# A change to a kernel

A Trainium2 kernel in raw Bass. Each change is traced through the code before it is run; then its result is given, and at the end why.

## The inputs

From the reference program:

~~~python
kernel_name = 'mk_decoder_preln_d2_seqx_r8_1dfb91'
~~~

The reference program's inputs, by name, type and shape:

~~~text
x: float32 [8, 128, 128]
ctx_1024: float32 [8, 128, 128]
mask_Bx1xSxS2_ik1: int32 [8, 1, 128, 128]
L0_attn_W_in: float32 [128, 128]
L0_attn_W_val: float32 [128, 128]
L0_attn_W_q: float32 [128, 128]
L0_attn_W_mix: float32 [4, 128]
L0_attn_W_rout: float32 [128, 128]
L0_attn_W_up: float32 [128, 128]
L0_attn_W_gate: float32 [128, 128]
L0_attn_W_down: float32 [128, 128]
L0_attn_logit_decay: float32 [4, 32]
L0_attn_initial_state: float32 [4, 32]
L0_xattn_Wq: float32 [128, 128]
L0_xattn_bq: float32 [128]
L0_xattn_Wk: float32 [128, 128]
L0_xattn_bk: float32 [128]
L0_xattn_Wv: float32 [128, 128]
L0_xattn_bv: float32 [128]
L0_xattn_Wo: float32 [128, 128]
L0_xattn_bo: float32 [128]
L0_ffn_router_w: float32 [16, 128]
L0_ffn_bias: float32 [16]
L0_ffn_gate_w: float32 [16, 128, 128]
L0_ffn_up_w: float32 [16, 128, 128]
L0_ffn_down_w: float32 [16, 128, 128]
L0_ffn_sh_gate_w: float32 [128, 256]
L0_ffn_sh_up_w: float32 [128, 256]
L0_ffn_sh_down_w: float32 [256, 128]
L1_attn_lt_w_in: float32 [384, 128]
L1_attn_lt_b_in: float32 [384]
L1_attn_lt_w_out: float32 [128, 128]
L1_attn_lt_b_out: float32 [128]
L1_attn_st_w_in: float32 [384, 128]
L1_attn_st_b_in: float32 [384]
L1_attn_st_w_out: float32 [128, 128]
L1_attn_st_b_out: float32 [128]
L1_attn_protos: float32 [8, 128]
L1_attn_fus_w: float32 [128, 256]
L1_attn_fus_b: float32 [128]
L1_ffn_centroids: float32 [8, 128]
L1_ffn_W1: float32 [8, 128, 512]
L1_ffn_b1: float32 [8, 512]
L1_ffn_W2: float32 [8, 512, 128]
L1_ffn_b2: float32 [8, 128]
~~~

## The kernel

This version passes the check below. Parts that the changes do not touch are left out, as marked.

~~~python
from contextlib import ExitStack
import concourse.bass as bass
from concourse import mybir
F32 = mybir.dt.float32
F16 = mybir.dt.float16
BF16 = mybir.dt.bfloat16
I32 = mybir.dt.int32
ALU = mybir.AluOpType
ACT = mybir.ActivationFunctionType
X = mybir.AxisListType.X
B, S, D = 8, 128, 128
H, HD = 16, 8
# ... lines 13 to 21 left out
E0, E0ALL = 16, 18
E1, FC1 = 8, 4
HALF = 4
DEPTH = 3
# ... lines 26 to 28 left out
class Pair:
    def __init__(self, kind, i, n, norm):
        self.kind, self.i, self.n, self.norm = kind, i, n, norm
def one(ap):
    return ap.rearrange("p a n -> p (a n)")
def program(nc, A, out):
    ctx = ExitStack()
    with ctx:
# ... lines 37 to 45 left out
        xnT = sb("xnT", [128, 2 * S])
# ... lines 47 to 126 left out
        comb = sb("comb", [128, E0ALL, B])
# ... lines 128 to 146 left out
        bk4, bk5, bk6, bk7 = (pb(f"bk{n}", 512) for n in (4, 5, 6, 7))
        bk7h = bk7[:, :].bitcast(F16)
        bank_a, bank_b = sc[0][:, 0:512], sc[0][:, 512:1024]
        bank_c, bank_d = sc[1][:, 0:512], sc[1][:, 512:1024]
        GATE = (bank_a, bank_b, bk6[:, :])
        UP = (bank_c, bank_d, bk7[:, :])
        AV, SUMS = bk6[:, 0:128], bk6[:, 128:256]
# ... lines 154 to 167 left out
        qk_ps, v_ps, rope_m, rope_rd, qkv_sb, v_sb = (
            sem(n) for n in ("qk_ps", "v_ps", "rope_m", "rope_rd", "qkv_sb", "v_sb"))
        u_hi, u_lo, u_stack_ps, u_qkT, u_s, u_max, u_mhi, u_m, u_qm_ps, u_qmT = (
            sem("u_" + n) for n in ("hi", "lo", "stack_ps", "qkT", "s", "max", "mhi", "m", "qm_ps", "qmT"))
        u_st, u_exp, u_vpad, u_av, u_rsum, u_norm = (
            sem("u_" + n) for n in ("st", "exp", "vpad", "av", "rsum", "norm"))
# ... lines 174 to 177 left out
                             "d_short_ps", "d_lx", "d_short", "d_shT_ps", "d_shT", "e_mask", "e_q", "e_any"))
        r_ps, r_low, r_exp, r_gates, gT_ps, gT_sb, b2_ps, chained = (
            sem(n) for n in ("r_ps", "r_low", "r_exp", "r_gates", "gT_ps", "gT_sb", "b2_ps", "chained"))
        x_hi, x_lo = sem("x_hi"), sem("x_lo")
        c_whi, c_wlo, c_gu, c_silu, c_act, c_ghi, c_glo, c_y, c_acc = (
            sem("c_" + n) for n in ("whi", "wlo", "gu", "silu", "act", "ghi", "glo", "y", "acc"))
        f_whi, f_wlo, f_h, f_gelu, f_hi_d, f_hi_a, f_lo, f_y, f_acc = (
            sem("f_" + n) for n in ("whi", "wlo", "h", "gelu", "hi_d", "hi_a", "lo", "y", "acc"))
        XN_B, XN_C, XN_D, XN_F = 8, 16, 24, 40
        XT_B, XT_C, XT_D, XT_F = 2, 6, 8, 12
        LN_B, LN_C, LN_D, LN_F = 2, 6, 8, 16
        X_HI = {LN_C: 0, LN_F: 2}
        XN_OF = {LN_C: XN_C, LN_F: XN_F}
        XT_OF = {LN_C: XT_C, LN_F: XT_F}
        UNITS_D = 8
        KIND = {"cross": 0, "long": 0, "segment": 1, "given": 2}
        OUT_B = 4
        OUT_D = 6
        def cross(i):
            return Pair("cross", i, 2 * i, i)
        def long(j):
            return Pair("long", j, UNITS_D + 4 * j, j)
        def segment(j):
            return Pair("segment", j, UNITS_D + 2 + 4 * j, None)
        def given(j):
            return Pair("given", j, UNITS_D + 2 * B + 2 * j, B // 2 + j)
# ... lines 204 to 212 stand in the diff
            if p.kind == "given":
                return xn[:, slot_of(p) + s, :], ctx_tok[:, p.i % 2, s, :], ctx_tok[:, p.i % 2, s, :]
            return qkv[:, s, 0:D], qkv[:, s, D:2 * D], qkv[:, s, 2 * D:]
        def attention_b(stage):
            n = B // 2
            for t in range(n + 2):
                stage(cross(t) if t < n else None, cross(t - 1) if 0 <= t - 1 < n else None,
                      cross(t - 2) if t >= 2 else None, nxt=cross(t + 1) if t + 1 < n else None,
                      ahead=LN_C if t == n else None, last=LN_C if t == n + 1 else None)
        def attention_de(stage):
            n = B // 2
            order = [pair(j) for j in range(n) for pair in (long, segment)] + [given(j) for j in range(n)]
            count = len(order)
            at = lambda t: order[t] if 0 <= t < count else None
            for t in range(count + 2):
                r, p, q, done = at(t), at(t - 1), at(t - 2), at(t - 3)
                nxt = at(t + 1)
                stage(r, p, q, nxt=nxt if nxt and nxt.kind != "segment" else None,
                      late=done if done and done.kind == "segment" else None,
                      ahead=LN_F if t == count else None, last=LN_F if t == count + 1 else None)
        B_QK, B_V, B_O = 0, 512, 640
        B_LT, B_ST, B_STO, B_FUS = 768, 1152, 1536, 1664
        def seq(b):
            return one(x_all[:, bass.ds(b, 1), :]) if not isinstance(b, int) else x_all[:, b, :]
        block = ctx.enter_context(nc.Block())
        @block.sync
        def _(sp):
# ... lines 240 to 258 left out
            with sp.Fori(1, E0ALL // DEPTH) as p:
# ... lines 260 to 285 left out
        def _(pool):
# ... lines 287 to 302 left out
            pool.memset(comb[:, 0:E0ALL - E0, :], 1.0)
# ... lines 304 to 315 left out
            def weights_low(e, slot):
                pool.wait_ge(c_whi, e + 1)
                pool.tensor_tensor(w0_lo[:, slot, :], w0[:, slot, :], w0_hi[:, slot, :], ALU.subtract)\
                    .then_inc(c_wlo, 1)
# ... lines 320 to 324 left out
            def copy_values(p, s):
                n = p.n + s
                _, _, v = parts(p, s)
                if p.kind == "cross":
                    pool.wait_ge(v_sb, n + 1)
                elif p.kind == "given":
# ... lines 331 to 338 left out
            def split_high(p, s):
# ... lines 340 to 345 left out
                if p.kind == "cross":
                    pool.wait_ge(rope_m, n + 1)
                elif p.kind == "given":
                    pool.wait_ge(ld_ctx[p.i % 2], 16 * (p.i // 2) + 16)
                    pool.wait_ge(xn_done, XN_D + 2 * p.norm + s + 1)
                else:
                    pool.wait_ge(qkv_sb, n + 1 - UNITS_D)
                if n >= 2:
                    back = 2 if p.kind == "cross" or p.kind == "given" and p.i or n < UNITS_D + 2 else 4
# ... lines 355 to 373 left out
            def stage(r, p, q, nxt=None, late=None, ahead=None, last=None):
# ... lines 375 to 383 left out
                if ahead:
                    rsqrt(ahead, 4, at=4)
                if ahead == LN_F:
                    weights1_low(0, 0)
                    weights1_low(1, 1)
                if nxt:
                    at = slot_of(nxt)
                    rsqrt((LN_B if nxt.kind == "cross" else LN_D) + nxt.norm, 2, at=at)
                    if nxt.kind == "given":
                        pool.wait_ge(e_any, 3 * nxt.i + 3)
                        pool.tensor_tensor(rstd_any[:, at:at + 2], rstd[:, at:at + 2], mask_any[:, :, 1], ALU.mult)\
                            .then_inc(e_q, 1)
                if r:
                    split_high(r, 1)
                    split_low(r, 1)
                if r and r.kind == "cross" and r.i:
                    weights_low(r.i - 1, r.i - 1)
            rsqrt(LN_B, 2)
            attention_b(stage)
            def gated_low(n, k):
                pool.wait_ge(c_ghi, n + 1)
                pool.tensor_tensor(gated_lo[:, k % DEPTH, :], gated[:, k % DEPTH, :], gated_hi[:, k % DEPTH, :],
                                   ALU.subtract).then_inc(c_glo, 1)
            rsqrt(LN_C + 1, 4)
            for k in range(2 * DEPTH):
                if k == 4:
                    weights_low(DEPTH, 0)
                gated_low(k, k)
            with pool.Fori(1, E0ALL // DEPTH - 1) as p:
                for k in range(2 * DEPTH):
                    if k % 2 == 0:
# ... lines 415 to 422 stand in the diff
            rsqrt(LN_F + 1, 4)
            weights1_low(2, 0)
            with pool.Fori(1, E1 // 2 - 1) as p:
                for k in range(2):
                    weights1_low(2 * p + k + 1, (k + 1) % 2)
            weights1_low(E1 - 1, 1)
        @block.scalar
        def _(act):
            def evac_xT(dst, src, count):
                act.wait_ge(xnT_ps, count)
                act.activation(dst, src, ACT.Copy).then_inc(xnT_sb, 1)
            def evac_parts(ffn, h):
                t, bank = slice(h * 512, (h + 1) * 512), (bk5, bk4)[h][:, :]
                evac_xT(xnT_all[:, t], bank, XT_OF[ffn] + h + 1)
                act.activation(xT_hi[:, t], bank, ACT.Copy).then_inc(x_hi, 1)
            evac_xT(xnT_all[:, 0:512], bk4[:, :], 1)
            evac_xT(xnT_all[:, 512:1024], bk5[:, :], 2)
            act.wait_ge(a_sub, 1)
            act.activation(mix_e[:, :, :], mix_e[:, :, :], ACT.Exp).then_inc(a_exp, 1)
            act.wait_ge(ld_wa, 32)
            act.activation(decay[:, :], decay_in[:, 0:1], ACT.Sigmoid)
            for h in range(2):
                act.wait_ge(a_proj, h + 1)
                act.activation(wg[:, h * 512:(h + 1) * 512], (bank_a, bank_b)[h], ACT.Sigmoid).then_inc(a_sig, 1)
            for k, (dst, banks) in enumerate(((cand, (bank_c, bank_d)), (local_gate, (bk4[:, :], bk5[:, :])))):
                for h in range(2):
                    act.wait_ge(a_proj, 3 + 2 * k + h)
# ... lines 450 to 454 left out
            def weights_high(e, count, slot):
                act.wait_ge(ld_w0[slot], 16 * count)
                if not (isinstance(e, int) and e < DEPTH):
                    act.wait_ge(c_y, 2 * e - 4 if not isinstance(e, int) else
                                1 + max(n for n in range(2 * E0ALL) if place(n)[0] == e - DEPTH))
                act.activation(w0_hi[:, slot, :], w0[:, slot, :], ACT.Copy).then_inc(c_whi, 1)
            def weights1_high(e, count, slot):
                act.wait_ge(ld_w1[slot], 16 * count)
                if not (isinstance(e, int) and e < 2):
                    act.wait_ge(f_y, 2 * e - 2)
                act.activation(w1_hi[:, slot, :], w1[:, slot, 0:1024], ACT.Copy).then_inc(f_whi, 1)
            def exp(n, half):
                act.wait_ge(u_st, 2 * n + 2 - half)
                act.activation(probs[:, n % 2, half, :], sc[half][:, :], ACT.Exp, scale=HD ** -0.5).then_inc(u_exp, 1)
            def values_in(r, s):
                if r.n >= 2:
                    act.wait_ge(u_vpad, r.n - 1 + s)
                act.wait_ge(v_ps, r.n + s + 1)
                act.activation(qkv[:, s, 2 * D:], bk6[:, 384:512], ACT.Copy).then_inc(v_sb, 1)
            def inputs(r, s):
                act.wait_ge(u_vpad, r.n - 1 + s)
                act.wait_ge(qk_ps, r.n + s + 1)
                act.activation(qkv[:, s, :], bk5[:, 0:384], ACT.Copy).then_inc(qkv_sb, 1)
            def stacks(n, s):
                act.wait_ge(u_stack_ps, n + 1)
                act.activation(qkT[:, s, :, :].rearrange("p a b -> p (a b)"), bk7h, ACT.Copy).then_inc(u_qkT, 1)
            def stacks_m(n, s):
                act.wait_ge(u_qm_ps, n + 1)
                act.activation(qmT[:, s, :, :].rearrange("p a b -> p (a b)"), bk7h[:, 0:512], ACT.Copy)\
                   .then_inc(u_qmT, 1)
            def stage(r, p, q, nxt=None, late=None, ahead=None, last=None):
# ... lines 486 to 492 stand in the diff
                    values_in(r, 0)
                if late:
                    act.wait_ge(d_shT_ps, late.i + 1)
                    act.activation(shortT[:, :, :].rearrange("p s t -> p (s t)"), bk4[:, 0:256], ACT.Copy)\
                       .then_inc(d_shT, 1)
                if p:
                    stacks(p.n + 1, 1)
                if r and r.kind in ("long", "segment"):
                    inputs(r, 0)
                if p:
                    stacks_m(p.n, 0)
                    exp(p.n, 1)
                    exp(p.n, 0)
                if r:
                    if r.kind == "cross" and p:
                        values_in(r, 1)
                    stacks(r.n, 0)
                    if r.kind == "cross" and not p:
                        values_in(r, 1)
                    if r.kind in ("long", "segment"):
                        inputs(r, 1)
                if q and q.kind == "segment":
                    act.wait_ge(d_short_ps, q.i + 1)
                    act.activation(longT[:, :, :].rearrange("p s t -> p (s t)"), bk4[:, 0:256], ACT.Identity,
                                   bias=lt_bo[:, 0:1]).then_inc(d_long, 1)
                if p:
                    stacks_m(p.n + 1, 1)
                if r and r.kind == "cross" and r.i:
                    weights_high(r.i - 1, 1, r.i - 1)
                if ahead:
                    evac_parts(ahead, 0)
                if ahead == LN_F:
                    weights1_high(0, 1, 0)
                    weights1_high(1, 1, 1)
            attention_b(stage)
            evac_parts(LN_C, 1)
            act.wait_ge(r_low, 1)
            act.activation(sg[:, :, :], sg[:, :, :], ACT.Exp, scale=-1.0).then_inc(r_exp, 1)
            def silu(n, k):
                act.wait_ge(c_gu, n + 1)
                act.activation(silu_h[:, k % DEPTH, :], GATE[k % DEPTH], ACT.Silu).then_inc(c_silu, 1)
            def gated_high(n, k):
                act.wait_ge(c_act, n + 1)
                act.activation(gated_hi[:, k % DEPTH, :], gated[:, k % DEPTH, :], ACT.Copy).then_inc(c_ghi, 1)
            for k in range(2 * DEPTH):
                silu(k, k)
                if k == 4:
                    weights_high(DEPTH, 2, 0)
                gated_high(k, k)
            with act.Fori(1, E0ALL // DEPTH - 1) as p:
                for k in range(2 * DEPTH):
                    silu(2 * DEPTH * p + k, k)
                    if k % 2 == 0:
                        weights_high(DEPTH * p + k // 2 + 1, p + 1 + (k // 2 + 1) // DEPTH, (k // 2 + 1) % DEPTH)
# ... lines 547 to 554 stand in the diff
            act.wait_ge(r_low, 2)
            act.activation(sg[:, :, 0:E1], sg[:, :, 0:E1], ACT.Exp, scale=-1.0)\
               .then_inc(r_exp, 1)
            def gelu(n, k):
                for fc in range(FC1):
                    act.wait_ge(f_h, 4 * n + fc + 1)
                    act.activation(hid[:, k % 2, fc, :], (bank_a, bank_b, bank_c, bank_d)[fc], ACT.Gelu,
                                   bias=w1[:, k // 2, 1024 + fc:1025 + fc]).then_inc(f_gelu, 1)
            def hidden_high(n, k):
                for fc in range(2, FC1):
                    act.wait_ge(f_gelu, 4 * n + fc + 1)
                    act.activation(hid_hi[:, k % 2, fc, :], hid[:, k % 2, fc, :], ACT.Copy).then_inc(f_hi_a, 1)
            for k in range(4):
                if k == 3:
                    weights1_high(2, 2, 0)
                gelu(k, k)
                hidden_high(k, k)
                if k == 2:
                    for h in range(2):
                        act.wait_ge(gT_ps, h + 1)
                        act.activation(gatesT[:, h * 512:(h + 1) * 512], (bk6, bk7)[h][0:E1, :], ACT.Copy)\
                           .then_inc(gT_sb, 1)
            with act.Fori(1, E1 // 2 - 1) as p:
                for k in range(4):
                    if k % 2 == 1:
                        weights1_high(2 * p + k // 2 + 1, p + 1 + k // 2, (k // 2 + 1) % 2)
                    gelu(4 * p + k, k)
# ... lines 582 to 588 left out
        def _(pe):
            def transposes(dst, first, count, at=0):
                for k in range(count):
                    pe.wait_ge(xn_done, first + k + 1)
                    mm = pe.transpose(dst[:, k * 128:(k + 1) * 128], xn[:, at + k, :], ident[:, :])
                mm.then_inc(xnT_ps, 1)
# ... lines 595 to 598 left out
            transposes(bk5[:, :], 4, 4, at=4)
# ... lines 600 to 603 left out
            for b in range(B):
                mm = pe.matmul(bk6[:, NS * b:NS * b + NS], xnT_all[:, b * S:(b + 1) * S], wa[:, 7 * D:],
# ... lines 606 to 610 left out
            for k, (bank, name) in enumerate(((bank_a, "in"), (bank_b, "in"), (bank_c, "val"), (bank_d, "val"),
                                              (bk4[:, :], "gate"), (bk5[:, :], "gate"))):
                project(bank, name, k % 2)
            pe.wait_ge(a_mix, 1)
            for b in range(B):
                mm = pe.transpose((bk6, bk7)[b // HALF][:, b % HALF * 128:b % HALF * 128 + 128],
                                  mix_rep[:, b, :], ident[:, :])
            mm.then_inc(a_mixT, 1)
            for h in range(2):
# ... lines 620 to 622 left out
                project((bank_c, bank_d)[h], "up", h)
# ... lines 624 to 686 left out
            def numerators(n, s, r):
# ... lines 688 to 690 left out
                if r and r.kind == "cross":
# ... lines 692 to 699 left out
            def sums(n, s):
                for i in FROM_LAST:
                    for g in range(G):
                        c = slice((i % 2 * G + g) * 128, (i % 2 * G + g + 1) * 128)
                        mm = pe.matmul(SUMS[32 * g:32 * g + 32, :], ones_pad[:, 32 * i:32 * i + 32],
                                       probs[:, s, i // 2, c], start=i == J - 1, stop=i == 0)
                mm.then_inc(u_av, 1)
            def read_out(h):
                pe.wait_ge(a_silu, 3 + h)
                pe.wait_ge(a_upg, h + 1)
                pe.wait_ge(a_read, h + 1)
                for b in range(HALF):
                    t = slice(h * 512 + b * 128, h * 512 + b * 128 + 128)
                    dst = (bk4, sc[0])[h][:, b * 128:(b + 1) * 128]
                    pe.matmul(dst, states[:, t], W["rout"], start=True, stop=False)
                    mm = pe.matmul(dst, local_gate[:, t], W["down"], start=False, stop=True)
                mm.then_inc(a_out, 1)
            def keep_busy(bank, count):
                for _ in range(count):
                    pe.matmul(bank.rearrange("p (g q) -> p g q", g=G), ident_h[:, :],
                              ident_h[:, :].unsqueeze(1).to_broadcast([128, G, S]), start=True, stop=True)
            def normed(r):
                if r.kind == "cross":
                    if r.i:
                        pe.wait_ge(rope_rd, r.n)
                    transposes(bk5[:, 0:256], XN_B + r.n, 2)
# ... lines 726 to 732 stand in the diff
                    pe.wait_ge(xnT_sb, XT_B + r.i + 1)
                    if s == 1:
                        pe.wait_ge(rope_rd, r.n + 1)
                    context = ctxT[:, r.i % 2, s, :]
                    add_bias(bk5[:, :], B_QK, 512)
                    out_q = bk5[:, :].rearrange("p (a b c) -> p a b c", a=2, b=2)
                    for k, lhs in enumerate((xnT[:, s * S:(s + 1) * S], context)):
                        mm = pe.matmul(out_q[:, :, k, :], lhs,
                                       wb[:, 2 * k * D:2 * (k + 1) * D].rearrange("p (a c) -> p a c", a=2),
                                       start=False, stop=True, skip_group_check=True)
                    mm.then_inc(qk_ps, 1)
                    if s == 1:
                        pe.wait_ge(v_sb, r.n + 1)
                    if q:
                        pe.wait_ge(u_norm, q.n + 1 + s)
                    add_bias(bk6[:, 384:512], B_V, 128)
                    pe.matmul(bk6[:, 384:512], context, wb[:, 4 * D:5 * D], start=False, stop=True,
                              skip_group_check=True).then_inc(v_ps, 1)
                elif r.kind in ("long", "segment"):
                    at, bias = (0, B_LT) if r.kind == "long" else (3, B_ST)
# ... lines 753 to 762 stand in the diff
                            pe.wait_ge(x_done, OUT_D + r.i - 1)
                        for k in range(2):
                            mm = pe.matmul(bk4[:, 384 + 8 * k:392 + 8 * k], xnT[:, k * S:(k + 1) * S], wd[:, 10 * D:],
                                           start=True, stop=True)
                        mm.then_inc(d_seg_ps, 1)
            def segments(r):
                pe.wait_ge(d_onehot, r.i + 1)
                for s in range(2):
                    mm = pe.matmul(bk4[:, 400 + 8 * s:408 + 8 * s], ones_f[:, :], onehot[:, s, :],
                                   start=True, stop=True)
                mm.then_inc(d_cnt_ps, 1)
            def outputs(q):
                pe.wait_ge(u_norm, q.n + 2)
                if q.kind == "given":
                    pe.wait_ge(x_done, OUT_D + B // 2)
                    if q.i:
                        pe.wait_ge(x_end, q.i)
                    for s in range(2):
                        mm = pe.transpose(bk4[:, 256 + 128 * s:384 + 128 * s], aoT[:, 2, s, :], ident[:, :])
                    mm.then_inc(given_ps, 1)
                if q.kind == "cross":
                    pe.wait_ge(x_done, 2 + q.i)
                    for s in range(2):
                        dst = bk4[:, 256 + 128 * s:384 + 128 * s]
                        add_bias(dst, B_O, 128)
                        mm = pe.matmul(dst, aoT[:, 0, s, :], wb[:, 5 * D:], start=False, stop=True,
# ... lines 789 to 792 left out
                pe.wait_ge(x_done, OUT_D + late.i)
                if r.kind == "segment":
                    pe.wait_ge(d_lx, 9 * r.i + 6)
                pe.matmul(bk4[:, 0:256], wd[:, 6 * D:7 * D], aoT[:, 0, :, :].rearrange("p s t -> p (s t)"),
                          start=True, stop=True)
                for s in range(2):
                    dst = bk4[:, 256 + 128 * s:384 + 128 * s]
                    add_bias(dst, B_STO, 128)
                    mm = pe.matmul(dst, aoT[:, 1, s, :], wd[:, 7 * D:8 * D], start=False, stop=True,
                                   skip_group_check=True)
                mm.then_inc(d_short_ps, 1)
            def late_transposes(late):
                pe.wait_ge(d_short, late.i + 1)
                pe.wait_ge(d_long, late.i + 1)
                for s in range(2):
                    mm = pe.transpose(bk4[:, 128 * s:128 * s + 128], short[:, s, :], ident[:, :])
                mm.then_inc(d_shT_ps, 1)
            def late_fusion(late):
                pe.wait_ge(d_shT, late.i + 1)
                for s in range(2):
                    dst = bk4[:, 256 + 128 * s:384 + 128 * s]
                    add_bias(dst, B_FUS, 128)
                    pe.matmul(dst, longT[:, s, :], wd[:, 8 * D:9 * D], start=False, stop=False,
                              skip_group_check=True)
                    mm = pe.matmul(dst, shortT[:, s, :], wd[:, 9 * D:10 * D], start=False, stop=True,
                                   skip_group_check=True)
                mm.then_inc(o_ps, 1)
# ... lines 820 to 825 stand in the diff
                    stack_T(p, 1)
                if r and r.kind == "long" and not p:
                    keep_busy(bank_d, 7)
                if r and r.kind in ("cross", "long"):
                    normed(r)
                if r and not p:
                    keep_busy(bank_d, 2)
                if late:
# ... lines 834 to 839 stand in the diff
                    inputs(r, 0, q)
                    if r.kind == "segment":
                        segments(r)
                if q:
                    numerators(q.n + 1, 1, r)
                if p:
# ... lines 846 to 856 stand in the diff
                if r and r.kind == "long" and not p:
                    keep_busy(bank_d, 10)
                if r:
                    stack_T(r, 0)
                if p:
                    scores_T(p, 0, 0, True)
                    scores(p, 1, 1)
                if r:
                    inputs(r, 1, q)
                if q and q.kind == "segment":
                    late_projections(q, r)
                elif q and q.kind != "long":
                    outputs(q)
                if p:
                    numerators(p.n, 0, r)
                    stack_maxima(p, 1, r)
                    sums(p.n, 0)
                if ahead:
                    transposes(bk5[:, :], XN_OF[ahead], 4, at=4)
            read_out(0)
            pe.wait_ge(ready, 4)
            pe.wait_ge(made, 2)
            pe.wait_ge(ld_wb, 7 * 16)
            pe.wait_ge(a_silu, 4)
            keep_busy(bk5[:, :], 18)
            attention_b(stage)
            def logits(ffn, h, weights, width):
                pe.wait_ge(xnT_sb, XT_OF[ffn] + h + 1)
                for b in range(HALF * h, HALF * (h + 1)):
                    mm = pe.matmul(bk6[:, width * b:width * (b + 1)], xnT_all[:, b * S:(b + 1) * S], weights,
# ... lines 887 to 890 left out
                slot, h = k // 2 % DEPTH, k % 2
                if isinstance(n, int):
                    e, h = place(n)
                    slot = e % DEPTH
                if h == 0:
                    pe.wait_ge(c_wlo, e + 1)
                t = slice(h * 512, (h + 1) * 512)
                for bank, c in ((GATE[k % DEPTH], slice(0, 128)), (UP[k % DEPTH], slice(128, 256))):
                    pe.matmul(bank, w0_hi[:, slot, c], xT_hi[:, t], start=True, stop=False)
                    pe.matmul(bank, w0_lo[:, slot, c], xT_hi[:, t], start=False, stop=False)
                    mm = pe.matmul(bank, w0_hi[:, slot, c], xT_lo[:, t], start=False, stop=True)
                mm.then_inc(c_gu, 1)
            def down(n, k):
                slot = place(n)[0] % DEPTH if isinstance(n, int) else k // 2 % DEPTH
                pe.wait_ge(c_ghi, n + 1)
                pe.wait_ge(c_glo, n + 1)
                if not (isinstance(n, int) and n < 2):
                    pe.wait_ge(c_acc, n - 1)
                for b in range(HALF):
                    t = slice(b * 128, (b + 1) * 128)
                    dst, g_hi, g_lo = (bk4, bk5)[k % 2][:, t], gated_hi[:, k % DEPTH, t], gated_lo[:, k % DEPTH, t]
                    pe.matmul(dst, g_hi, w0_hi[:, slot, 256:384], start=True, stop=False)
                    pe.matmul(dst, g_hi, w0_lo[:, slot, 256:384], start=False, stop=False)
                    mm = pe.matmul(dst, g_lo, w0_hi[:, slot, 256:384], start=False, stop=True)
                mm.then_inc(c_y, 1)
            pe.wait_ge(u_norm, UNITS_D)
            logits(LN_C, 0, r_w[:, 0:E0], E0)
# ... lines 918 to 923 stand in the diff
            pe.wait_ge(r_low, 1)
            gate_up(0, 2, 2)
            for k in range(2 * DEPTH):
                down(k, k)
                gate_up((k + 3) // 2, k + 3, (k + 3) % (2 * DEPTH))
            with pe.Fori(1, E0ALL // DEPTH - 1) as p:
                for k in range(2 * DEPTH):
                    down(2 * DEPTH * p + k, k)
                    gate_up(DEPTH * p + (k + 3) // 2, 2 * DEPTH * p + k + 3, (k + 3) % (2 * DEPTH))
            last = 2 * E0ALL - 2 * DEPTH
            for k in range(2 * DEPTH):
                down(last + k, k)
                if k < DEPTH:
                    gate_up((last + k + 3) // 2, last + k + 3, k + 3)
            attention_de(stage)
            def hidden(e, n, k):
                slot, h = k // 2, k % 2
                if h == 0:
                    pe.wait_ge(f_wlo, e + 1)
                t = slice(h * 512, (h + 1) * 512)
                for fc in range(FC1):
                    if not (isinstance(n, int) and n == 0):
                        pe.wait_ge(f_gelu, 4 * n - 3 + fc)
                    bank, c = (bank_a, bank_b, bank_c, bank_d)[fc], slice(fc * 128, (fc + 1) * 128)
                    pe.matmul(bank, w1_hi[:, slot, c], xT_hi[:, t], start=True, stop=False)
                    pe.matmul(bank, w1_lo[:, slot, c], xT_hi[:, t], start=False, stop=False)
                    pe.matmul(bank, w1_hi[:, slot, c], xT_lo[:, t], start=False, stop=True).then_inc(f_h, 1)
            def mixed(n, k, first):
                slot, h = k // 2, k % 2
                pe.wait_ge(f_hi_d, 2 * n + 2)
                pe.wait_ge(f_hi_a, 2 * n + 2)
                if not first:
                    pe.wait_ge(f_acc, n - 1)
                for b in range(HALF):
                    t = slice(b * 128, (b + 1) * 128)
                    dst = (bk4, bk5)[h][:, t]
                    for fc in range(FC1):
                        c = slice(512 + fc * 128, 512 + (fc + 1) * 128)
                        pe.matmul(dst, hid_hi[:, h, fc, t], w1_hi[:, slot, c], start=b == 0 and fc == 0, stop=False,
                                  skip_group_check=True)
                        pe.matmul(dst, hid_hi[:, h, fc, t], w1_lo[:, slot, c], start=False, stop=False,
                                  skip_group_check=True)
                for fp in range(2):
                    pe.wait_ge(f_lo, 2 * n + fp + 1)
                    for b in range(HALF):
                        t = slice(b * 128, (b + 1) * 128)
                        for fc in (2 * fp, 2 * fp + 1):
                            c = slice(512 + fc * 128, 512 + (fc + 1) * 128)
                            mm = pe.matmul((bk4, bk5)[h][:, t], hid_lo[:, h, fc, t], w1_hi[:, slot, c], start=False,
                                           stop=fc == FC1 - 1, skip_group_check=True)
                mm.then_inc(f_y, 1)
            pe.wait_ge(u_norm, UNITS_D + 24)
# ... lines 976 to 981 stand in the diff
            for k in range(4):
                hidden((k + 1) // 2, k + 1, (k + 1) % 4)
                mixed(k, k, k < 2)
                if k == 1:
                    pe.wait_ge(r_gates, 1)
                    for b in range(B):
                        mm = pe.transpose((bk6, bk7)[b // HALF][0:E1, b % HALF * 128:b % HALF * 128 + 128],
                                          gates1[:, b, :], ident[:, :])
                        if b % HALF == HALF - 1:
                            mm.then_inc(gT_ps, 1)
                    for h in range(2):
                        pe.wait_ge(gT_sb, h + 1)
                        for b in range(HALF):
                            t = h * 512 + b * 128
                            mm = pe.matmul((bk6, bk7)[h][:, b * 128:(b + 1) * 128], gatesT[:, t:t + 128], b2_sb[:, :],
                                           start=True, stop=True)
                        mm.then_inc(b2_ps, 1)
            with pe.Fori(1, E1 // 2 - 1) as p:
                for k in range(4):
                    hidden(2 * p + (k + 1) // 2, 4 * p + k + 1, (k + 1) % 4)
                    mixed(4 * p + k, k, False)
            last = 2 * E1 - 4
            for k in range(4):
                if k < 3:
                    hidden(E1 - 2 + (k + 1) // 2, last + k + 1, k + 1)
                mixed(last + k, k, False)
        @block.vector
        def _(dve):
            def norm_stats(first, count, group, at=0, early=0):
                dve.sem_inc(wait_held, 1)
                for k in range(early, count):
                    op = dve.bn_stats(stats[:, at + k, :], seq(first + k))
                op.then_inc(ln_stats, 1)
                dve.wait_ge(ln_stats, 2 * group + 1)
                dve.sem_inc(wait_held, 1)
                for k in range(count):
                    op = dve.bn_aggr(mv[:, at + k, :], stats[:, at + k, :])
                op.then_inc(ln_stats, 1)
# ... lines 1020 to 1023 left out
            def norm_apply(first, count, group, at=0, scale=rstd):
                dve.wait_ge(ln_step, LN_STEPS * group + LN_STEPS)
                for k in range(count):
                    dve.tensor_scalar(xn[:, at + k, :], seq(first + k), mv[:, at + k, 0:1],
                                      scale[:, at + k:at + k + 1], ALU.subtract, ALU.mult).then_inc(xn_done, 1)
            dve.wait_ge(ld_x, 16)
            norm_stats(0, 4, 0)
            norm_stats(4, 4, 1, at=4)
            norm_apply(0, 4, 0)
            norm_apply(4, 4, 1, at=4)
            mix = bk6[:, 0:B * NS].rearrange("p (b n) -> p b n", b=B)
# ... lines 1035 to 1069 left out
            def read(h):
# ... lines 1071 to 1075 left out
                dve.tensor_tensor(local_gate[:, t], (bank_c, bank_d)[h], local_gate[:, t], ALU.mult).then_inc(a_upg, 1)
# ... lines 1077 to 1080 left out
                dve.tensor_tensor(states[:, t], (bk6, bk7)[h][:, :], wg[:, t], ALU.mult).then_inc(a_read, 1)
# ... lines 1082 to 1091 left out
            norm_stats(0, 2, LN_B)
            read(1)
            norm_apply(0, 2, LN_B)
# ... lines 1095 to 1108 left out
            def normalise(q, s):
# ... lines 1110 to 1112 left out
                if s == 0 and q.i:
                    free = {"cross": (o_ps, q.i), "long": (d_short_ps, q.i), "segment": (d_short_ps, q.i),
# ... lines 1115 to 1118 left out
            def rotate(p, s):
# ... lines 1120 to 1123 left out
                dve.tensor_tensor(rope_c[:, s, :], bk5[:, 0:256], rope[:, 0:256], ALU.mult)
                dve.tensor_tensor(rope_s[:, s, :], bk5[:, 256:512], rope[:, 256:512], ALU.mult).then_inc(rope_rd, 1)
# ... lines 1126 to 1185 left out
            def outputs(q):
                at = bk4[:, 256:512].rearrange("p (s d) -> p s d", s=2)
                if q.kind == "cross":
                    dve.wait_ge(o_ps, q.i + 1)
                    dve.tensor_tensor(both(q.i), at, both(q.i), ALU.add).then_inc(x_done, 1)
                elif q.kind == "given":
                    dve.wait_ge(given_ps, q.i + 1)
                    dve.tensor_tensor(both(q.i), at, both(q.i), ALU.add).then_inc(x_end, 1)
                elif q.kind == "segment":
# ... lines 1195 to 1202 left out
            def low_part(ffn, h):
                t = slice(h * 512, (h + 1) * 512)
                dve.wait_ge(x_hi, X_HI[ffn] + h + 1)
# ... lines 1206 to 1208 left out
            def stage(r, p, q, nxt=None, late=None, ahead=None, last=None):
# ... lines 1210 to 1215 left out
                if r and r.kind == "cross":
                    rotate(r, 0)
                if r and r.kind == "cross" and not p:
# ... lines 1219 to 1222 left out
                if ahead:
                    if ahead == LN_C:
# ... lines 1225 to 1227 left out
                    norm_stats(0, 4, ahead, at=4)
                if last:
                    low_part(last, 0)
# ... lines 1231 to 1238 left out
                if ahead:
                    norm_apply(0, 4, ahead, at=4)
                if nxt:
# ... lines 1242 to 1247 left out
                    norm_stats(2 * nxt.i, 2, (LN_B if nxt.kind == "cross" else LN_D) + nxt.norm, at=slot_of(nxt))
                elif r and r.kind == "given":
                    inputs_given(r)
                if r and r.kind == "cross":
                    rotate(r, 1)
                if r and r.kind == "long":
# ... lines 1254 to 1260 left out
                if nxt:
# ... lines 1262 to 1267 left out
                    norm_apply(2 * nxt.i, 2, (LN_B if nxt.kind == "cross" else LN_D) + nxt.norm, at=at, scale=scale)
                if q and q.kind in ("cross", "given"):
                    outputs(q)
                if last:
                    if last == LN_C:
# ... lines 1273 to 1281 left out
            norm_stats(4, 4, LN_C + 1, early=2)
            norm_apply(4, 4, LN_C + 1)
# ... lines 1284 to 1302 left out
            def add_experts(y, done, weights, e, n, k, h, before):
# ... lines 1304 to 1306 left out
                for b in range(HALF):
                    bb = HALF * h + b
                    w = weights[:, e, bb:bb + 1] if isinstance(e, int) else one(weights[:, bass.ds(e, 1), bb:bb + 1])
                    op = dve.scalar_tensor_tensor(x_all[:, bb, :], (bk4, bk5)[k % 2][:, b * 128:(b + 1) * 128], w,
# ... lines 1311 to 1341 left out
            def route_weights():
                top(4, ranked, left, E0)
                link(dve.tensor_tensor(sg[:, :, :], sg[:, :, :], picked[:, :, :], ALU.mult))
                link(dve.tensor_reduce(wsum[:, :], sg[:, :, :], X, ALU.add))
                link(dve.tensor_scalar(wsum[:, :], wsum[:, :], 1e-20, None, ALU.add))
                link(dve.reciprocal(wsum[:, :], wsum[:, :]))
                link(dve.scalar_tensor_tensor(comb[:, E0ALL - E0:, :].rearrange("p e b -> p b e"), sg[:, :, :], 2.5,
                                              wsum[:, :].unsqueeze(2).to_broadcast([128, B, E0]), ALU.mult, ALU.mult))
            dve.wait_ge(r_ps, 1)
            dve.tensor_scalar(sg[:, :, :], bk6[:, 0:B * E0].rearrange("p (b e) -> p b e", b=B), -88.0, None, ALU.max)\
               .then_inc(r_low, 1)
            def of_step(n):
                return place(n)[0], n, n, place(n)[1], last_of_half(n)
            for k in range(3):
                gate(k, k)
            for k, route in enumerate((route_scores, route_groups, route_ranked, route_weights)):
                route()
                add_experts(c_y, c_acc, comb, *of_step(k))
                gate(k + 3, k + 3)
            for k in range(4, 6):
                add_experts(c_y, c_acc, comb, *of_step(k))
                gate(k + 3, k + 3)
            with dve.Fori(1, E0ALL // DEPTH - 1) as p:
                for k in range(2 * DEPTH):
                    n = 2 * DEPTH * p + k
                    add_experts(c_y, c_acc, comb, DEPTH * p + k // 2, n, k, k % 2, n - 2)
                    gate(2 * DEPTH * p + k + 3, k + 3)
# ... lines 1369 to 1381 stand in the diff
            norm_apply(4, 4, LN_F + 1)
            low_part(LN_F, 1)
            dve.wait_ge(r_ps, 2)
            dve.tensor_scalar(sg[:, :, 0:E1], bk6[:, 0:B * E1].rearrange("p (b e) -> p b e", b=B), -88.0, None, ALU.max)\
               .then_inc(r_low, 1)
            def split_hidden(n, k):
                for fc in range(2):
                    dve.wait_ge(f_gelu, 4 * n + fc + 1)
                    dve.tensor_copy(hid_hi[:, k % 2, fc, :], hid[:, k % 2, fc, :]).then_inc(f_hi_d, 1)
                for fp, high in enumerate((f_hi_d, f_hi_a)):
                    fc = slice(2 * fp, 2 * fp + 2)
                    dve.wait_ge(high, 2 * n + 2)
                    dve.tensor_tensor(hid_lo[:, k % 2, fc, :], hid[:, k % 2, fc, :], hid_hi[:, k % 2, fc, :],
                                      ALU.subtract).then_inc(f_lo, 1)
            split_hidden(0, 0)
            dve.wait_ge(r_exp, 2)
            s1 = sg[:, :, 0:E1]
            link(dve.tensor_scalar(s1, s1, 1.0, None, ALU.add))
            link(dve.reciprocal(ranked1[:, :, 0:E1], s1))
            split_hidden(1, 1)
            top(2, ranked1, left1, E1)
            link(dve.tensor_tensor(s1, ranked1[:, :, 0:E1], picked[:, :, 0:E1], ALU.mult))
            link(dve.tensor_reduce(wsum[:, :], s1, X, ALU.add))
            link(dve.reciprocal(wsum[:, :], wsum[:, :]))
            wide = wsum[:, :].unsqueeze(2).to_broadcast([128, B, E1])
            dve.tensor_tensor(gates1[:, :, :], s1, wide, ALU.mult).then_inc(r_gates, 1)
            dve.tensor_tensor(comb1[:, :, :].rearrange("p e b -> p b e"), s1, wide, ALU.mult)
            for h in range(2):
                xs = x_all[:, HALF * h:HALF * (h + 1), :].rearrange("p b d -> p (b d)")
                dve.wait_ge(b2_ps, h + 1)
                op = dve.tensor_tensor(xs, (bk6, bk7)[h][:, :], xs, ALU.add)
# ... lines 1413 to 1480 left out
~~~

## The check

Each version is built for the chip and then run in the instruction-level simulator with its race detector on. The run must end, and the outputs must be finite and agree with the reference within bounds. A version can fail by a data race, a semaphore race, a deadlock, NaN or inf, wrong values, a read of memory that it has not written, or a refusal by the build. The simulator fills memory that was never written with NaN and refuses most reads of bytes that still belong to an earlier tile.

## Change 1, to the kernel above

~~~diff
--- before.py
+++ after.py
@@ -204,9 +204,13 @@
         def slot_of(p):
             return 2 if p.kind == "given" and p.i % 2 == 0 else 0
         def place(n):
-            return (n % 2, n // 2) if n < 4 else (n // 2, n % 2)
+            if n < 4:
+                return n % 2, n // 2
+            return {33: (17, 0), 34: (16, 1)}.get(n, (n // 2, n % 2))
         def last_of_half(n):
             return max((m for m in range(n) if place(m)[1] == place(n)[1]), default=None)
+        def rows_of(p):
+            return bk6[:, 256:512] if p.kind == "long" and p.i == 0 else bk5[:, 0:256]
         def stacks_of(p):
             return (q_seg, k_seg, SPLIT_ROWS + BITS) if p.kind == "segment" else (q_stack, k_stack, SPLIT_ROWS)
         def parts(p, s):
@@ -415,8 +419,8 @@
                         weights_low(DEPTH * p + k // 2 + 1, (k // 2 + 1) % DEPTH)
                     gated_low(2 * DEPTH * p + k, k)
             for k in range(2 * DEPTH):
-                if k in (0, 2):
-                    weights_low(E0ALL - 2 + k // 2, (k // 2 + 1) % DEPTH)
+                if k < 2:
+                    weights_low(E0ALL - 2 + k, k + 1)
                 gated_low(2 * E0ALL - 2 * DEPTH + k, k)
             rsqrt(LN_D, 2)
             attention_de(stage)
@@ -486,7 +490,7 @@
                 if q:
                     exp(q.n + 1, 1)
                 if r and r.kind in ("cross", "long"):
-                    evac_xT(xnT[:, :], bk5[:, 0:256], (XT_B if r.kind == "cross" else XT_D) + r.i + 1)
+                    evac_xT(xnT[:, :], rows_of(r), (XT_B if r.kind == "cross" else XT_D) + r.i + 1)
                 if q:
                     exp(q.n + 1, 0)
                 if r and r.kind == "cross":
@@ -547,8 +551,8 @@
                     gated_high(2 * DEPTH * p + k, k)
             for k in range(2 * DEPTH):
                 silu(2 * E0ALL - 2 * DEPTH + k, k)
-                if k in (0, 2):
-                    weights_high(E0ALL - 2 + k // 2, E0ALL // DEPTH, (k // 2 + 1) % DEPTH)
+                if k < 2:
+                    weights_high(E0ALL - 2 + k, E0ALL // DEPTH, k + 1)
                 gated_high(2 * E0ALL - 2 * DEPTH + k, k)
             attention_de(stage)
             evac_parts(LN_F, 1)
@@ -726,7 +730,7 @@
                 else:
                     if r.i:
                         pe.wait_ge(qkv_sb, 4 * r.i)
-                    transposes(bk5[:, 0:256], XN_D + 2 * r.norm, 2)
+                    transposes(rows_of(r), XN_D + 2 * r.norm, 2)
             def inputs(r, s, q):
                 if r.kind == "cross":
                     pe.wait_ge(ld_ctx_t[r.i % 2], 16 * (r.i // 2) + 16)
@@ -753,10 +757,12 @@
                     pe.wait_ge(xnT_sb, XT_D + r.i + 1)
                     if s == 1 or r.kind == "segment":
                         pe.wait_ge(qkv_sb, r.n + s - UNITS_D)
+                    elif r.i == 0:
+                        pe.wait_ge(c_acc, 2 * E0ALL)
                     add_bias(bk5[:, 0:384], bias, 384)
                     pe.matmul(bk5[:, 0:384], xnT[:, s * S:(s + 1) * S], wd[:, at * D:(at + 3) * D],
                               start=False, stop=True, skip_group_check=True).then_inc(qk_ps, 1)
-                    if s == 1 and r.kind == "long":
+                    if s == (1 if r.i else 0) and r.kind == "long":
                         if r.i >= 1:
                             pe.wait_ge(d_lx, 9 * r.i - 3)
                         if r.i >= 2:
@@ -820,6 +826,8 @@
             def stage(r, p, q, nxt=None, late=None, ahead=None, last=None):
                 if p:
                     scores(p, 0, 0)
+                if p and not q:
+                    keep_busy(bank_d, 7)
                 if q:
                     scores_T(q, 1, 1, p)
                 if p:
@@ -834,6 +842,9 @@
                     late_transposes(late)
                 if q:
                     scores_T(q, 1, 0, p)
+                if last:
+                    pe.wait_ge(x_hi, X_HI[last] + 1)
+                    keep_busy(bk5[:, :], 5)
                 if p:
                     scores(p, 0, 1)
                 if r:
@@ -846,11 +857,15 @@
                     stack_maxima(p, 0, True)
                 if q:
                     sums(q.n + 1, 1)
+                if last:
+                    keep_busy(bk5[:, :], 5)
                 if late:
                     late_fusion(late)
                 if p:
                     scores(p, 1, 0)
                     scores_T(p, 0, 1, True)
+                if ahead:
+                    keep_busy(bk5[:, :], 4)
                 if r and r.kind == "cross" and not p:
                     read_out(1)
                     keep_busy(bank_d, 2)
@@ -918,6 +933,7 @@
             pe.wait_ge(x_lo, 1)
             gate_up(0, 0, 0)
             gate_up(1, 1, 1)
+            keep_busy(bk5[:, :], 3)
             transposes(bk4[:, :], XN_C + 4, 4)
             logits(LN_C, 1, r_w[:, 0:E0], E0)
             pe.wait_ge(x_lo, 2)
@@ -976,6 +992,7 @@
             logits(LN_F, 0, r_w[:, E0:], E1)
             pe.wait_ge(x_lo, 3)
             hidden(0, 0, 0)
+            keep_busy(bk5[:, :], 2)
             transposes(bk4[:, :], XN_F + 4, 4)
             logits(LN_F, 1, r_w[:, E0:], E1)
             pe.wait_ge(x_lo, 4)
@@ -1369,13 +1386,14 @@
             last = 2 * E0ALL - 2 * DEPTH
             for k in range(2 * DEPTH):
                 if k == 2 * DEPTH - 1:
-                    dve.wait_ge(c_acc, last + k)
-                    norm_stats(0, 2, LN_D)
+                    norm_apply(0, 2, LN_D)
                 add_experts(c_y, c_acc, comb, *of_step(last + k))
                 if k < DEPTH:
                     gate(last + k + 3, k + 3)
+                if k == DEPTH:
+                    dve.wait_ge(c_acc, last + k + 1)
+                    norm_stats(0, 2, LN_D)
             dve.wait_ge(c_acc, 2 * E0ALL)
-            norm_apply(0, 2, LN_D)
             attention_de(stage)
             dve.wait_ge(x_end, B // 2)
             norm_stats(4, 4, LN_F + 1, early=2)
~~~

### Trace

1. Hunks in order.
 - `place`: steps 33 and 34 swap to (17,0) and (16,1). `rows_of`: long(0) uses `bk6[:, 256:512]`, all others `bk5[:, 0:256]`.
 - Pool and Act tails: expert 17's low and high weights move from k=2 to k=1. Touches `w0_lo`, `w0_hi` slot 2, `c_whi`, `c_wlo`.
 - Act evacuation and PE `normed` use `rows_of(r)`.
 - PE `inputs`: long(0), s=0 waits `c_acc` 36; its segment logits to `bk4[:, 384:400]` move from s=1 to s=0.
 - PE `stage`: `keep_busy` on `bank_d` for p without q; on `bk5` for `last` (twice, after a wait on `x_hi`) and for `ahead`.
 - PE: `keep_busy(bk5, 3)` before the LN_C second-half transposes, `keep_busy(bk5, 2)` before LN_F's.
 - DVE tail: `norm_stats(0, 2, LN_D)` goes after step 33, `norm_apply` before step 35. Touches `stats`, `mv`, `xn` slots 0-1.

2. Step order. The tail runs n=30..35 as (15,0), (15,1), (16,0), (17,0), (16,1), (17,1). Each expert has both halves exactly once. The `Fori(1, 5)` loops cover 6..29; the loop's last `gate_up` is p=4, k=5: n=32, e=16, slot 1, h=0, matching `place(32)`. In `gate_up(33)`, e=17 and slot=2, and h=0 triggers `pe.wait_ge(c_wlo, e + 1)`, 18. Step 34 uses slot 1 and step 35 slot 2, both covered by waits already passed. `down` uses slots 2, 1, 2 through `place(n)[0] % DEPTH`. `down(33, 3)` writes bk5 and `add_experts` with k=n=33 reads index 1, bk5. The pairing holds.

3. Does any accumulate on `x_all` lose its predecessor? `last_of_half` gives 32→30, 33→32, 34→31, 35→34. These are the true previous writers of each half. The waiting lines inside `add_experts` are left out, but the argument passed is the right one.

4. Weights for 17. Act: `silu(31)`, then `weights_high(17, 6, 2)`, which waits `ld_w0[2]` 96 and `c_y` at 1 + 29 = 30 (expert 14's last step is 29). `down(29)` precedes `gate_up(32)` on PE and needs `c_ghi` and `c_glo` 30 and `c_acc` 28, all from work ahead of this point. Expert 14's slot-2 hi and lo weights are no longer read once `c_y` is 30; Pool's `weights_low(17, 2)` follows `c_whi` 18, which inherits that. Expert 16: `c_y` 28 covers expert 13, whose last step is 27.

5. Can PE block at `gate_up(33)`? It needs Pool's `weights_low(17)`, behind `gated_low(30)`, which needs `c_ghi` 31. Act gives that before `silu(31)`. `silu(31)` needs `gate_up(31)`, issued at p=4, k=4. `gate(30)` follows `add_experts(27)` on DVE. Nothing in the chain needs `gate_up(33)`, so there is no cycle. Bank reuse: `gate_up(33)` follows `down(30)`, whose `c_ghi` 31 wait implies that silu and the gate multiply of step 30 have read their banks.

6. DVE statistics. Half 0 receives its last addition at n=33. At k=3 the code runs `add_experts(33)`, then `dve.wait_ge(c_acc, last + k + 1)`, 34, then the statistics. Sequences 0 and 1 are final, and the explicit wait matters because the Trainium skill's Vector engine page says that queue order alone does not make a same-engine read-after-write safe. Steps 34 and 35 touch half 1 only. The group number stays 8, so `ln_stats` goes 16→18 in sequence.

7. Does `norm_apply` before `add_experts(35)` deadlock? It waits `ln_step` for group 8, produced by Pool's `rsqrt(LN_D, 2)` after `gated_low(35)`. That needs `c_ghi` 36, then `c_act` 36 from `gate(35)`, which DVE issued at k=2. `gate_up(35)` follows `down(32)`, needing `c_acc` 31. None of this needs `add_experts(35)`, and `rsqrt`'s statistics came at k=3. No cycle. `xn` slots 0-1 were last read by the LN_C second-half transposes, finished long before through `xnT_ps`, `x_hi` and `x_lo`.

8. The first DE transposes can now run while DVE still reads bk5 for step 35. They target `bk6[:, 256:512]`. bk6 is `GATE[2]`, last written by `gate_up(35)` and read by `silu(35)`; PE's `down(35)` already waited `c_ghi` 36, behind that silu in Act's order and through `c_act`. Act reads the same `rows_of(r)`, and `pe.wait_ge(xnT_sb, XT_D + r.i + 1)` orders later PE writes after the read. No q exists at t=0, so `AV` and `SUMS` have no group open in bk6 for the first-matmul bit clear to spoil.

9. The first bk5 write for long(0) is in `inputs(r, 0)`. Since s=0 and the kind is long, the `elif r.i == 0` branch waits `c_acc` 36. That covers both `add_experts(34)` on bk4 and `add_experts(35)` on bk5. The moved segment logits into bk4 follow this wait, and both halves of `xnT` came from one evacuation, so k=1 is readable at s=0. For r.i ≥ 1 the condition is still s == 1. `d_seg_ps` rises once either way. The earlier `keep_busy(bank_d, 7)` writes `UP[1]`, released by `down(34)`.

10. `keep_busy(bank_d, 7)` at t=1. In B, `read_out(1)` in stage 0 waited `a_upg` 2, the DVE read of bank_d; in DE the expert readers are done. Is `scores(p, 0, 0)` being read from bank_d? The body of `scores` is left out, but the alternation is half 0, `scores_T(q, 1, 1)` on `sc[1]`, `scores_T(q, 1, 0)` on `sc[0]`, half 1; exp reads `sc[half]`. With q absent, no scores of this attention have been written to `sc[1]` yet, so with those earlier readers done bank_d is idle here.

11. `ahead` filler on bk5. In B, p is cross(3), whose second projection in bk5 is read by `rotate(p, 1)`, ending in `rope_rd`. This stage's `stack_T(p, 1)` comes earlier on PE and consumes the stacks derived from that rotation; its waits are left out, yet its data cannot exist before the read. In DE, p and q are given pairs and take rows from `xn` and `ctx_tok`, so bk5 has been idle since segment(3). The real transposes into bk5 come afterwards on the same queue, and matmuls complete in program order.

12. `last` filler. `x_hi` reaches 1 after LN_C's first half and 3 after LN_F's first; `X_HI[last] + 1` gives 1 and 3. Act's copy into `xnT_all` precedes the `x_hi` copy from the same bank, so both reads are over. Act produces this at the end of the `ahead` stage from PE work of that stage only, so no cycle forms. Could DVE's `low_part` read bk5? Its body is left out; the printed part waits on `x_hi`, and both `xnT_all` and `xT_hi` are in SBUF for it. No printed line shows a PSUM read.

13. The two fillers before second-half transposes follow `x_lo` 1 and 3, so bk5 has no reader; the next users, `down(1)` and `mixed(1)`, start with start=True. The operand `bk5[:, :]` is 512 fp32 columns, one bank, the form already used with count 18.

14. Weighing: no printed line yields a race or cycle. The riskiest new access is the early LN_D path past step 35. It is closed by rows in bk6 behind `c_ghi` 36 and by the `c_acc` 36 wait before bk5 and bk4. The residue is the unseen bodies of `low_part` and `scores`. The forecast is a pass.

Verdict before the run: it passes the check (chance of passing: 86 in 100).

### Result

The version passed the check. It also gave the right result on a Trainium2 chip.

## Why change 1 passed

A near version failed with a data race:

~~~text
PsumBankConflict: PSUM bank conflict (core 0): Activation READ(bk6) and the earlier PE WRITE(bk6) both use PSUM bank 6, partitions 0-31, and nothing orders them: the earlier instruction is PE instruction #107 and engine Activation is only synchronized with PE instructions through #92.
Prior Instruction I-1717 :  PE Matmult out=[dt.float32@bk6_set:[[512, 128], [1, 512]]] in=[dt.float16@ident_h_set:[[128, 128], [0, 4], [1, 128]], dt.float16@ident_h_set:[[128, 128], [1, 128]]] start_tensor_calc=True stop_tensor_calc=True tile_size=(128, 128) tile_position=(0, 0) 
[cut]
~~~

From that version to this one:

~~~diff
--- before.py
+++ after.py
@@ -828,5 +828,5 @@
                     scores(p, 0, 0)
                 if p and not q:
-                    keep_busy(bk6[:, :], 7)
+                    keep_busy(bank_d, 7)
                 if q:
                     scores_T(q, 1, 1, p)
~~~

In attention_b's second stage, p exists and q does not. The filler after `scores(p, 0, 0)` must pick a bank that no engine still reads. `keep_busy(bank_d, 7)` does. In B, `read_out(1)` waited `a_upg` 2, DVE's read of bank_d. In DE, `down(34)` waited `c_ghi` 35, behind silu and gate of step 34, the last user of `UP[1]`. The printed `exp` reads bank_d through `sc[1]`, and without q none is pending.

The near version differs only in writing bk6. Its message names that filler: a PE matmul of `ident_h`, 512 columns into bk6, against an Activation read with nothing ordering them. The reader is likely `values_in(r, 1)` of cross(0), which copies `bk6[:, 384:512]`. With no p, Act runs it after `stacks(r.n, 0)`. PE's printed wait before the s=1 value matmul is `v_sb` 1, and no printed line makes the filler wait for `v_sb` 2.

The deciding rule comes from the message and the Trainium skill's PSUM page: two engines on one bank and quadrant need an order, even at different columns. Filler results are never used, yet its writes still count. The near version on a chip: not run.

The trace in hindsight. The forecast was right. Step 10 decided it: it asked who still reads bank_d, and closed B with `a_upg` 2 and the absence of q. Step 9 added `down(34)` for DE. Step 10 rested on the left-out body of `scores`, step 11 on the waits of `stack_T`, step 12 on `low_part`; step 3 on the left-out waits of `add_experts`. The simulator pass settles those doubts for the simulator, and the chip run gave the right result. Step 14 ranked another access as riskiest; the near failure shows that the bank chosen for this filler was also a narrow choice.

To carry over. When filler matmuls are added to keep the PE busy, list every engine's pending reads of the whole target PSUM bank at that stage, the first stage without q included, and find the wait that orders each one before the filler.
